# A change to a kernel

A Trainium2 kernel in raw Bass. Each change is traced through the code before it is run; then its result is given, and at the end why.

## The inputs

The reference program's inputs, by name, type and shape:

~~~text
x: float32 [6250, 256]
src: int32 [106250]
dst: int32 [106250]
L0_gnn_W1: float32 [256, 64]
L0_gnn_b1: float32 [64]
L0_gnn_W2: float32 [64, 1024]
L0_gnn_b2: float32 [1024]
L0_ffn_gate_w: float32 [256, 16]
L0_ffn_gate_b: float32 [16]
L0_ffn_w1: float32 [16, 256, 512]
L0_ffn_b1: float32 [16, 512]
L0_ffn_w2: float32 [16, 512, 256]
L0_ffn_b2: float32 [16, 256]
L0_ffn_gamma: float32 [256]
L0_ffn_beta: float32 [256]
~~~

## The kernel

This version passes the check below. Parts that the changes do not touch are left out, as marked.

~~~python
import concourse.bass as bass
from concourse import mybir
from contextlib import ExitStack
P = 128
N, C = 6250, 256
EDGES = 106250
HID = 64
E, F = 16, 512
NT = -(-N // P)
LAST = N - (NT - 1) * P
EPS = 1e-5
EC = EDGES // P
ETAIL = EDGES - EC * P
GC = 32
NCH = 832
NG = NCH // GC
PAD_INDEX = 8191
LO_BITS = 7
BLK = -(-NCH // P)
GT = 7
NGT = NT // GT
CAP = 6400
MT = 114
XROWS = E * CAP
WCOLS = 2 * C * F // P
assert MT * P >= 2 * N + E * (P - 1) and MT % 2 == 0 and N + P <= CAP
assert NG * GC == NCH and NG % 2 == 0 and NGT * GT == NT and NGT % 2 == 1
def build(nc, x, src, dst, gW1, gb1, gW2, gb2, gate_w, gate_b, w1, b1, w2, b2, gamma, beta, out):
    fp32, bf16, fp16 = mybir.dt.float32, mybir.dt.bfloat16, mybir.dt.float16
    i32, u32 = mybir.dt.int32, mybir.dt.uint32
    ALU = mybir.AluOpType
    ACT = mybir.ActivationFunctionType
    AX = mybir.AxisListType
    ds = bass.ds
    ctx = ExitStack()
    with ctx:
        def sb(name, shape, dt):
            return ctx.enter_context(nc.sbuf_tensor(name, shape, dt))
        def sem(name):
            return ctx.enter_context(nc.semaphore(name))
        lo_rows = nc.dram_tensor("lo_rows", (NCH, P), bf16, kind="Internal").ap()
        xs = nc.dram_tensor("xs", (XROWS, C), fp32, kind="Internal").ap()
        ys = nc.dram_tensor("ys", (MT * P, C), fp32, kind="Internal").ap()
        W = sb("W", [P, E * WCOLS], fp32)
        XH = sb("XH", [P, NT, C], fp32)
        RB = 14336
        R = sb("R", [P, RB // 4], fp32)
        def carve(base, start):
            at = [start]
            def take(dims, dt):
                size = {fp32: 4, i32: 4, u32: 4, bf16: 2, fp16: 2}[dt]
                n = size
                for d in dims:
                    n *= d
                n = -(-n // 4) * 4
                v = base[:, at[0] // 4:(at[0] + n) // 4]
                if dt != fp32:
                    v = v.bitcast(dt)
                at[0] += n
                if len(dims) == 2:
                    v = v.rearrange("p (a b) -> p a b", a=dims[0])
                elif len(dims) == 3:
                    v = v.rearrange("p (a b c) -> p a b c", a=dims[0], b=dims[1])
                elif len(dims) == 4:
                    v = v.rearrange("p (a b c d) -> p a b c d", a=dims[0], b=dims[1], c=dims[2])
                return v
            return take, at
        EARLY = 4
        MIDDLE = 9
        take, at = carve(W, EARLY * WCOLS * 4)
        iota_lo = take([P, GC], bf16)
        iota_hi = take([NT, GC], bf16)
# ... lines 73 to 81 left out
        take, at = carve(W, ints)
# ... lines 83 to 86 left out
        take, at = carve(R, 0)
# ... lines 88 to 103 left out
        take, at = carve(W, EARLY * WCOLS * 4)
# ... lines 105 to 107 left out
        take, at = carve(W, MIDDLE * WCOLS * 4)
# ... lines 109 to 113 left out
        take, at = carve(R, 0)
        zrows = take([C], fp32)
        coef = take([4, C], fp32)
        assert at[0] <= RB
        take, at = carve(R, 0)
        X3 = take([2, C], fp32)
        XT3 = take([2, 2, P], fp32)
        H3 = take([2, F], fp32)
        HT3 = take([2, 4, P], fp32)
        O3 = take([2, C], fp32)
        assert at[0] <= RB
        take, at = carve(W, 0)
        picks = [take([GT, 2, C], fp32) for _ in range(2)]
        xn4 = take([2, GT, C], fp32)
        acc4 = take([2, GT, C], fp32)
# ... lines 129 to 142 left out
        ident = sb("ident", [P, P], fp32)
# ... lines 144 to 151 left out
        gateb_bc = sb("gateb_bc", [P, E], fp32)
        gb1_col = sb("gb1_col", [HID, 1], fp32)
        b1T = sb("b1T", [P, E, 4], fp32)
        b2_sb = sb("b2_sb", [E, C], fp32)
        nmr = sb("nmr", [P, NT], fp32)
        rstd = sb("rstd", [P, NT], fp32)
        sd = sb("sd", [P, NT], fp32)
# ... lines 159 to 170 left out
        IDX = sb("IDX", [P, NT, 2], fp32)
        TOPV = sb("TOPV", [P, NT, 2], fp32)
        SLOT = sb("SLOT", [P, NT, 2], fp32)
        WT = sb("WT", [P, 2, NT], fp32)
# ... lines 175 to 188 left out
        tile_e = sb("tile_e", [1, P], i32)
        tile_r = sb("tile_r", [1, P], i32)
        dbase = sb("dbase", [P, E], fp32)
        GM = sb("GM", [P, NT, E], fp32)
        SLOTI = sb("SLOTI", [P, NT, 2], i32)
        PS = ctx.enter_context(nc.psum_tensor("PS", [P, 8, 512], fp32))
        def wt1(e_col, k):
            return W[:, ds(e_col + k * F, F)]
        def wt2(e_col, j):
            return W[:, ds(e_col + 2 * F + j * C, C)]
        def load_expert(eng, e, done):
            eng.dma_start(W[:, e * WCOLS:e * WCOLS + 2 * F],
                          w1[e].rearrange("(p k) f -> p (k f)", k=2)).then_inc(done, 16)
            eng.dma_start(W[:, e * WCOLS + 2 * F:(e + 1) * WCOLS],
                          w2[e].rearrange("(p j) h -> p (j h)", j=4)).then_inc(done, 16)
        weights_in = sem("weights_in")
        late_in = sem("late_in")
        experts_ready = sem("experts_ready")
        wait_mark = sem("wait_mark")
        def linker(eng, signal, start=0):
            state = [start, 0]
            def link(ins):
                state[1] += 1
                ins.then_inc(signal, 1)
                eng.wait_ge(signal, state[0] + state[1])
            def rebase(base):
                state[0], state[1] = base, 0
            link.rebase = rebase
            link.state = state
            return link
        def wait_past(eng, signal, count):
            if not isinstance(count, int) or count > 0:
                eng.wait_ge(signal, count)
        consts_set = sem("consts_set")
        pads_set = sem("pads_set")
        idx_in = sem("idx_in")
        x_loaded = sem("x_loaded")
        small_in = sem("small_in")
# ... lines 227 to 258 left out
        z_done = sem("z_done")
        z_ready = sem("z_ready")
        sig_ready = sem("sig_ready")
        S1_DEG = 0
        S1_ACC = 1
        N_CONSTS = 16
        with nc.Block() as block:
# ... lines 266 to 272 left out
                def const(ins):
                    ins.then_inc(consts_set, 1)
                    made[0] += 1
# ... lines 276 to 302 left out
            def _(sp):
                sp.wait_ge(pads_set, 3)
                for a, b in ((dst, dst_i), (src, src_i)):
                    sp.dma_start(b[:, 0:EC], a[0:EC * P].rearrange("(p c) -> p c", p=P)).then_inc(idx_in, 16)
                    sp.dma_start(b[0:ETAIL, EC:EC + 1],
                                 a[EC * P:EDGES].rearrange("(p c) -> p c", p=ETAIL)).then_inc(idx_in, 16)
                sp.dma_start(XH[:, 0:NT - 1, :],
                             x[0:(NT - 1) * P, :].rearrange("(t p) c -> p t c", p=P)).then_inc(x_loaded, 16)
                sp.dma_start(XH[0:LAST, NT - 1, :], x[(NT - 1) * P:N, :]).then_inc(x_loaded, 16)
                for e in range(EARLY):
                    load_expert(sp, e, weights_in)
                sp.wait_ge(loT_copied, 2)
                sp.dma_start(lo_rows[0:(BLK - 1) * P, :].rearrange("(b q) m -> q b m", q=P),
                             loT[:, 0:BLK - 1, :]).then_inc(lo_stored, 16)
                sp.dma_start(lo_rows[(BLK - 1) * P:NCH, :],
                             loT[0:NCH - (BLK - 1) * P, BLK - 1, :]).then_inc(lo_stored, 16)
                sp.wait_ge(lo_stored, 32)
                def load_lo(g, u):
                    sp.dma_start(lo_bc[:, u, :],
                                 lo_rows[ds(g * GC, GC), :].rearrange("c m -> (c m)").partition_broadcast(P)
                                 ).then_inc(lo_bc_in[u], 16)
                sp.wait_ge(idx_split, 4)
                load_lo(0, 0)
                load_lo(1, 1)
                with sp.Fori(1, NG // 2) as i:
                    for u in range(2):
                        sp.wait_ge(oht_ready, 2 * i + (u - 1))
                        load_lo(2 * i + u, u)
                sp.wait_ge(src_free, NG + 2)
                sp.dma_start(gW2_sb[0:HID, :], gW2).then_inc(gb2_in, 16)
                sp.dma_start(gb2_bc, gb2.partition_broadcast(P)).then_inc(gb2_in, 16)
            @block.scalar
            def _(act):
                act.dma_start(gw_sb[:, :, :], gate_w.rearrange("(p k) e -> p k e", k=2)).then_inc(small_in, 16)
                act.dma_start(gateb_bc[:, :], gate_b.partition_broadcast(P)).then_inc(small_in, 16)
                act.dma_start(gW1_sb[:, :, :], gW1.rearrange("(k p) h -> p k h", p=P)).then_inc(small_in, 16)
                act.dma_start(gb1_col[:, :], gb1.rearrange("(p o) -> p o", o=1)).then_inc(small_in, 16)
                act.dma_start(b1T[:, :, :], b1.rearrange("e (p j) -> p e j", j=4)).then_inc(small_in, 16)
                act.dma_start(b2_sb[:, :], b2).then_inc(small_in, 16)
                act.wait_ge(lo_turned, 1)
                turned = PS[:, 2, :].bitcast(bf16).rearrange("p (b m) -> p b m", m=P)
# ... lines 344 to 369 left out
                act.wait_ge(th_done, 1)
                act.wait_ge(small_in, 96)
                act.activation(th[:, :], PS[0:HID, 3, 0:1], ACT.Relu, bias=gb1_col[:, :],
                               scale=1.0 / N).then_inc(th_bcast, 1)
# ... lines 374 to 378 left out
            def _(pe):
# ... lines 380 to 400 left out
                HC = GC // 2
# ... lines 402 to 411 left out
                def scatter(g, u):
                    pe.wait_ge(weighted_ready, g + 1)
                    for c in range(GC):
                        last = nc.tensor.matmul(PS[:, S1_ACC, 0:2 * NT], oh_lo[:, u, :, c],
                                                weighted[:, u, :, :, c], start=False, stop=False)
                    last.then_inc(src_free, 1)
# ... lines 418 to 429 left out
                for k in range(2):
                    for t in range(NT):
                        last = nc.tensor.matmul(PS[:, 2, k:k + 1], XH[:, t, k * P:(k + 1) * P], wts[:, t:t + 1],
                                                start=(t == 0), stop=(t == NT - 1))
                last.then_inc(v_done, 1)
                pe.wait_ge(v_copied, 1)
                pe.wait_ge(small_in, 96)
                for k in range(2):
                    last = nc.tensor.matmul(PS[0:HID, 3, 0:1], gW1_sb[:, k, :], vcol[:, k:k + 1],
                                            start=(k == 0), stop=(k == 1))
                last.then_inc(th_done, 1)
# ... lines 441 to 447 left out
            def _(dve):
# ... lines 449 to 459 left out
                def onehot(into, part, values, g, size):
                    return nc.vector.tensor_tensor(into, part[:, ds(g * GC, GC)].unsqueeze(1)
                                                   .to_broadcast([P, size, GC]), values, ALU.is_equal)
# ... lines 463 to 487 left out
                PER = 2 * 12
                def select_lo(g, u, turn):
                    dve.wait_ge(lo_bc_in[u], 16 * turn + 16)
                    nc.vector.tensor_scalar(oh_t[:, u, :], lo_bc[:, u, :], iota_p[:, :], None,
                                            ALU.is_equal).then_inc(oht_ready, 1)
# ... lines 493 to 527 left out
                HALF = NG // 4
# ... lines 529 to 544 left out
                link(nc.vector.tensor_tensor(tmpa[:, :], PS[:, S1_ACC, 0:NT], tmpa[:, :], ALU.add))
                link(nc.vector.tensor_tensor(tmpa[:, :], tmpa[:, :], dis[:, :], ALU.add))
                nc.vector.tensor_tensor(wts[:, :], tmpa[:, :], dis[:, :], ALU.mult).then_inc(node_w, 1)
                dve.wait_ge(z_done, 1)
                for q in range(2):
                    ins = nc.vector.tensor_tensor(gb2_bc[:, q * 512:(q + 1) * 512], PS[:, 4 + q, :],
                                                  gb2_bc[:, q * 512:(q + 1) * 512], ALU.add)
# ... lines 552 to 583 left out
        e_ready = sem("e_ready")
        def pairs(eng, body):
            for u in range(2):
                body(u, 0, u, False)
            with eng.Fori(1, NGT // 2) as i:
                for u in range(2):
                    body(2 * i + u, i, u, False)
            body(NGT - 1, NGT // 2, 0, True)
        with nc.Block() as block:
            @block.sync
            def _(sp):
                for e in range(EARLY, MIDDLE):
                    load_expert(sp, e, weights_in)
                def load_x(g, i, u, last):
                    sp.wait_ge(xin_free, g + 1)
                    head = (GT - 1) * P
                    rows = LAST if last else P
                    sp.dma_start(x_in[:, u, 0:GT - 1, :],
                                 x[ds(g * (GT * P), head), :].rearrange("(t p) c -> p t c", p=P)
                                 ).then_inc(xin_in[u], 16)
                    sp.dma_start(x_in[0:rows, u, GT - 1, :], x[ds(g * (GT * P) + head, rows), :]
                                 ).then_inc(xin_in[u], 16)
                pairs(sp, load_x)
                sp.wait_ge(pads_ready, 1)
                sp.wait_ge(zrows_set, 1)
                with sp.Fori(0, E // 2) as e:
                    row = sp.value_load(pad_i[0:1, ds(e, 1)], min_val=0, max_val=XROWS - P)
                    sp.dma_start(xs[ds(row, P), :], zrows).then_inc(pads_in, 16)
                for u in range(2):
                    sp.wait_ge(xn_sent[u], 16 * 2 * GT * (NGT - NGT // 2 if u == 0 else NGT // 2))
                sp.wait_ge(pads_in, 16 * E)
            @block.gpsimd
            def _(pool):
                def send(g, i, u, last):
                    pool.wait_ge(slots_ready, g + 1)
                    pool.sem_inc(wait_mark, 1)
                    for j in range(GT):
                        rows = LAST if last and j == GT - 1 else P
                        for k in range(2):
                            nc.gpsimd.indirect_dma_start(
                                out=xs[:, :], out_offset=bass.IndirectOffsetOnAxis(ap=slot_i[0:rows, u, j, k:k + 1], axis=0),
                                in_=xn[0:rows, u, j, :], in_offset=None).then_inc(xn_sent[u], 16)
                nc.gpsimd.memset(zrows, 0.0).then_inc(zrows_set, 1)
                pairs(pool, send)
            @block.scalar
            def _(act):
                def normalise(g, i, u, last):
                    act.wait_ge(var2, g + 1)
                    act.activation(sd[:, ds(g * GT, GT)], tmpa[:, ds(g * GT, GT)], ACT.Sqrt).then_inc(sd2, 1)
                    act.wait_ge(norm2, g + 1)
                    wait_past(act, xn_sent[u], (16 * 2 * GT) * i)
                    for j in range(GT):
                        row = XH[:, ds(g * GT + j, 1), :].rearrange("p o c -> p (o c)")
                        nc.scalar.activation(xn[:, u, j, :], row, ACT.Identity, bias=nmr[:, ds(g * GT + j, 1)],
                                             scale=rstd[:, ds(g * GT + j, 1)]).then_inc(xn_ready, 1)
                    wait_past(act, logits_done, g + 0)
                    for b in range(4):
                        n = 2 if b < 3 else 1
                        act.wait_ge(turned2, 4 * g + (b + 1))
                        act.activation(xnT[:, 2 * b:2 * b + n], PS[:, b, 0:n * C].rearrange("p (j k m) -> p j k m", j=n, k=2),
                                       ACT.Copy).then_inc(turned2_read, 1)
                pairs(act, normalise)
                act.wait_ge(pads_ready, 1)
                act.wait_ge(zrows_set, 1)
                with act.Fori(E // 2, E) as e:
                    row = act.value_load(pad_i[0:1, ds(e, 1)], min_val=0, max_val=XROWS - P)
                    act.dma_start(xs[ds(row, P), :], zrows).then_inc(pads_in, 16)
                act.wait_ge(d_ready, 1)
                act.activation(sd[:, :], tmpa[:, :], ACT.Exp).then_inc(e_ready, 1)
            @block.tensor
            def _(pe):
                def gate(g, i, u, last):
                    for b in range(4):
                        n = 2 if b < 3 else 1
                        pe.wait_ge(xn_ready, GT * g + (2 * b + n))
                        wait_past(pe, turned2_read, 4 * g + 0)
                        for j in range(n):
                            for k in range(2):
                                last_ins = nc.tensor.transpose(
                                    PS[:, b, j * C + k * P:j * C + (k + 1) * P],
                                    xn[:, u, 2 * b + j, :].rearrange("p (c k) -> p k c", k=2)[:, k, :], ident[:, :])
                        last_ins.then_inc(turned2, 1)
                    pe.wait_ge(turned2_read, 4 * g + 4)
                    wait_past(pe, logits_read, g + 0)
                    for j in range(GT):
                        for k in range(2):
                            last_ins = nc.tensor.matmul(PS[:, 4, j * E:(j + 1) * E], xnT[:, j, k, :], gw_sb[:, k, :],
                                                        start=(k == 0), stop=(k == 1))
                    last_ins.then_inc(logits_done, 1)
                    pe.wait_ge(counted, g + 1)
                    s = cnt_in[:, :, :].rearrange("p j e -> p (j e)")
                    nc.tensor.matmul(PS[:, 5, 0:(GT + 1) * E], upper[:, :], s, start=True, stop=False)
                    for j in range(GT):
                        o = PS[:, 5, (j + 1) * E:(GT + 1) * E].rearrange("p (j e) -> p j e", e=E)
                        last_ins = nc.tensor.matmul(o, onesb[:, :], cnt_in[:, j:j + 1, :].to_broadcast([P, GT - j, E]),
                                                    start=False, stop=(j == GT - 1))
                    last_ins.then_inc(prefixed, 1)
                pairs(pe, gate)
                pe.wait_ge(tab_ready, 1)
                nc.tensor.transpose(PS[0:1, 6, 0:P], et[:, 0:1], ident[:, :])
                nc.tensor.transpose(PS[0:1, 6, P:2 * P], et[:, 1:2], ident[:, :]).then_inc(tab_turned, 1)
            @block.vector
            def _(dve):
# ... lines 687 to 689 left out
                A_STEPS, B_STEPS = 6 + 2, 3 + 1 + 2 + 2 + 4
# ... lines 691 to 800 left out
                link(nc.vector.reciprocal(WT[:, 0, :], tmpb[:, :]))
                link(nc.vector.tensor_tensor(WT[:, 1, :], WT[:, 0, :], sd[:, :], ALU.mult))
        x3_in = [sem("x3_in0"), sem("x3_in1")]
        x_turned = sem("x_turned")
        xt_copied = sem("xt_copied")
        mm1_done = sem("mm1_done")
        h_copied = sem("h_copied")
        h_turned = sem("h_turned")
        relu_act = sem("relu_act")
        relu_dve = sem("relu_dve")
        mm2_done = sem("mm2_done")
        o_copied = sem("o_copied")
        o_sent = [sem("o_sent0"), sem("o_sent1")]
        pool3 = sem("pool3")
        with nc.Block() as block:
            def odd_even(eng, body):
                body(1, 1, 0)
                body(2, 0, 1)
                with eng.Fori(1, (MT - 2) // 2) as i:
                    body(2 * i + 1, 1, i)
                    body(2 * i + 2, 0, i + 1)
            @block.sync
            def _(sp):
                def load(t, u):
                    row = sp.value_load(tile_r[0:1, ds(t, 1)], min_val=0, max_val=XROWS - P)
                    sp.dma_start(X3[:, u, :], xs[ds(row, P), :]).then_inc(x3_in[u], 16)
                def store(t, u):
                    sp.wait_ge(o_copied, t + 3)
                    sp.dma_start(ys[ds(t * P, P), :], O3[:, u, :]).then_inc(o_sent[u], 16)
                load(0, 0)
                load(1, 1)
                sp.wait_ge(x_turned, 1)
                load(2, 0)
                sp.wait_ge(x_turned, 2)
                load(3, 1)
                store(0, 0)
                with sp.Fori(1, MT // 2 - 1) as i:
                    for u in range(2):
                        sp.wait_ge(x_turned, 2 * i + (u + 1))
                        load(2 * i + (u + 2), u)
                        store(2 * i + (u - 1), 1 - u)
                store(MT - 3, 1)
                store(MT - 2, 0)
                store(MT - 1, 1)
                for u in range(2):
                    sp.wait_ge(o_sent[u], 16 * (MT // 2))
            @block.tensor
            def _(pe):
                def turn_x(t, u, half):
                    pe.wait_ge(x3_in[u], 16 * half + 16)
                    cols = X3[:, u, :].rearrange("p (c k) -> p k c", k=2)
                    for k in range(2):
                        last = nc.tensor.transpose(PS[:, u, k * P:(k + 1) * P], cols[:, k, :], ident[:, :])
                    last.then_inc(x_turned, 1)
                def up(t, u, e):
                    pe.wait_ge(xt_copied, t + 1)
                    pe.wait_ge(experts_ready, e + 1)
                    for k in range(2):
                        last = nc.tensor.matmul(PS[:, 2 + u, :], XT3[:, u, k, :], wt1(e * WCOLS, k),
                                                start=(k == 0), stop=(k == 1))
                    last.then_inc(mm1_done, 1)
                def turn_h(t, u):
                    pe.wait_ge(h_copied, t + 1)
                    cols = H3[:, u, :].rearrange("p (c j) -> p j c", j=4)
                    for j in range(4):
                        last = nc.tensor.transpose(PS[:, 4 + j // 2, (j % 2) * P:(j % 2 + 1) * P], cols[:, j, :], ident[:, :])
                    last.then_inc(h_turned, 1)
                def down(t, u, e):
                    pe.wait_ge(relu_act, t + 1)
                    pe.wait_ge(relu_dve, t + 1)
                    pe.wait_ge(o_copied, t + 1)
                    for j in range(4):
                        last = nc.tensor.matmul(PS[:, 6 + u, 0:C], HT3[:, u, j, :], wt2(e * WCOLS, j),
                                                start=(j == 0), stop=(j == 3))
                    last.then_inc(mm2_done, 1)
                def expert_of(t):
                    return pe.value_load(tile_e[0:1, t:t + 1], min_val=0, max_val=E - 1)
                pe.sem_inc(o_copied, 2)
                pe.wait_ge(weights_in, 32 * MIDDLE)
                pe.sem_inc(experts_ready, MIDDLE)
                turn_x(0, 0, 0)
                e_up = expert_of(0)
                turn_x(1, 1, 0)
                up(0, 0, e_up)
                e_next = expert_of(1)
                turn_h(0, 0)
                for t in range(1, MT):
                    u = t % 2
                    e_down, e_up = e_up, e_next
                    if t > 1:
                        pe.wait_ge(h_copied, t - 1)
                    up(t, u, e_up)
                    if t + 1 < MT:
                        pe.wait_ge(xt_copied, t)
                        turn_x(t + 1, 1 - u, (t + 1) // 2)
                    down(t - 1, 1 - u, e_down)
                    if t + 1 < MT:
                        e_next = expert_of(t + 1)
                    turn_h(t, u)
                down(MT - 1, 1, e_up)
            @block.scalar
            def _(act):
                def copy_x(t, u):
                    act.wait_ge(x_turned, t + 1)
                    act.activation(XT3[:, u], PS[:, u, 0:C].rearrange("p (k m) -> p k m", k=2), ACT.Copy
                                   ).then_inc(xt_copied, 1)
                def relu(t, u):
                    act.wait_ge(h_turned, t + 1)
                    e = act.value_load(tile_e[0:1, ds(t, 1)], min_val=0, max_val=E - 1)
                    for j in (0, 1):
                        last = act.activation(HT3[:, u, j, :], PS[:, 4 + j // 2, (j % 2) * P:(j % 2 + 1) * P], ACT.Relu,
                                              bias=b1T[:, ds(e, 1), j])
                    last.then_inc(relu_act, 1)
                copy_x(0, 0)
                copy_x(1, 1)
                relu(0, 0)
                def step(t, u, i):
                    act.wait_ge(mm1_done, t + 0)
                    copy_x(t + 1, 1 - u)
                    wait_past(act, mm2_done, t - 1)
                    relu(t, u)
                odd_even(act, step)
                act.wait_ge(mm2_done, MT - 2)
                relu(MT - 1, 1)
            @block.vector
            def _(dve):
                def copy_h(t, u):
                    dve.wait_ge(mm1_done, t + 1)
                    nc.vector.tensor_copy(H3[:, u, :], PS[:, 2 + u, :]).then_inc(h_copied, 1)
                def relu(t, u):
                    dve.wait_ge(h_turned, t + 1)
                    e = dve.value_load(tile_e[0:1, ds(t, 1)], min_val=0, max_val=E - 1)
                    for j in (2, 3):
                        last = nc.vector.tensor_scalar(HT3[:, u, j, :], PS[:, 4 + j // 2, (j % 2) * P:(j % 2 + 1) * P],
                                                       b1T[:, ds(e, 1), j], 0.0, ALU.add, ALU.max)
                    last.then_inc(relu_dve, 1)
                def copy_o(t, u, half):
                    dve.wait_ge(mm2_done, t + 1)
                    wait_past(dve, o_sent[u], 16 * half)
                    nc.vector.tensor_copy(O3[:, u, :], PS[:, 6 + u, 0:C]).then_inc(o_copied, 1)
                copy_h(0, 0)
                relu(0, 0)
                def step(t, u, i):
                    wait_past(dve, h_turned, t - 1)
                    copy_h(t, u)
                    copy_o(t - 1, 1 - u, i if u == 1 else i - 1)
                    relu(t, u)
                odd_even(dve, step)
                dve.wait_ge(h_turned, MT - 2)
                copy_h(MT - 1, 1)
                copy_o(MT - 2, 0, MT // 2 - 1)
                relu(MT - 1, 1)
                copy_o(MT - 1, 1, MT // 2 - 1)
            @block.gpsimd
            def _(pool):
                for e in range(MIDDLE, E):
                    load_expert(pool, e, late_in)
                    pool.wait_ge(late_in, 32 * (e - MIDDLE + 1))
                    pool.sem_inc(experts_ready, 1)
                link = linker(pool, pool3)
                PER = 2 * 9 + 2
                with pool.Fori(0, NGT) as g:
                    link.rebase(g * PER)
                    tiles = ds(g * GT, GT)
                    for k in range(2):
                        link(nc.gpsimd.tensor_tensor(oh[:, k], iota16[:, :].unsqueeze(1).to_broadcast([P, GT, E]),
                                                     IDX[:, tiles, k:k + 1].to_broadcast([P, GT, E]), ALU.subtract))
                        pool.sem_inc(wait_mark, 1)
                        link(nc.gpsimd.tensor_scalar(oh[:, k], oh[:, k], 0.0, None, ALU.is_equal))
                        link(nc.gpsimd.tensor_tensor(prodq[:, :, :], oh[:, k],
                                                     dbase[:, :].unsqueeze(1).to_broadcast([P, GT, E]), ALU.mult))
                        for half in (8, 4, 2, 1):
                            link(nc.gpsimd.tensor_tensor(prodq[:, :, 0:half], prodq[:, :, 0:half],
                                                         prodq[:, :, half:2 * half], ALU.add))
                        link(nc.gpsimd.tensor_tensor(SLOT[:, tiles, k:k + 1], SLOT[:, tiles, k:k + 1],
                                                     prodq[:, :, 0:1], ALU.add))
                        link(nc.gpsimd.tensor_tensor(oh[:, k], oh[:, k],
                                                     WT[:, k, tiles].unsqueeze(2).to_broadcast([P, GT, E]), ALU.mult))
                    link(nc.gpsimd.tensor_tensor(GM[:, tiles, :], oh[:, 0], oh[:, 1], ALU.add))
                    link(nc.gpsimd.tensor_copy(SLOTI[:, tiles, :], SLOT[:, tiles, :]))
                    assert link.state[1] == PER, link.state
# ... lines 982 to 1001 left out
        def base_bank(u, j):
            return 2 + (j + u) % 6
        def bank_before(u, j):
            earlier = [d for d in range(1, GT + j + 1)
                       if base_bank(u if d <= j else 1 - u, (j - d) % GT) == base_bank(u, j)]
            return earlier[0]
        with nc.Block() as block:
            @block.sync
            def _(sp):
                sp.dma_start(gamma_bc, gamma.partition_broadcast(P)).then_inc(affine_in, 16)
                sp.dma_start(beta_bc, beta.partition_broadcast(P)).then_inc(affine_in, 16)
                def store(g, i, u, last):
                    sp.wait_ge(out_ready, g + 1)
                    full = GT - 1 if last else GT
                    sp.dma_start(out[ds(g * (GT * P), full * P), :].rearrange("(t p) c -> p t c", p=P),
                                 out4[:, u, 0:full]).then_inc(out_sent[u], 16)
                    if last:
                        sp.dma_start(out[(NT - 1) * P:N, :], out4[0:LAST, u, GT - 1, :]).then_inc(out_sent[u], 16)
                pairs(sp, store)
                sp.wait_ge(out_sent[0], 16 * (NGT // 2 + 2))
                sp.wait_ge(out_sent[1], 16 * (NGT // 2))
            @block.gpsimd
            def _(pool):
                def pick(g, i, u, last):
                    wait_past(pool, picks_free, g - 1)
                    nc.gpsimd.tensor_copy(gidx[u], SLOTI[:, ds(g * GT, GT), :].rearrange("p t k -> p (t k)")
                                          ).then_inc(idx_copied, 1)
                    pool.wait_ge(idx_copied, g + 1)
                    pool.sem_inc(wait_mark, 1)
                    for j in range(GT):
                        rows = LAST if last and j == GT - 1 else P
                        for k in range(2):
                            nc.gpsimd.indirect_dma_start(
                                out=picks[u][0:rows, j, k, :], out_offset=None, in_=ys[:, :],
                                in_offset=bass.IndirectOffsetOnAxis(ap=gidx[u][0:rows, 2 * j + k:2 * j + k + 1], axis=0)
                            ).then_inc(picks_in[u], 16)
                pairs(pool, pick)
            @block.scalar
            def _(act):
                def front(g, u):
                    wait_past(act, base_done, GT * (g - 1))
                    act.activation(gm_s[:, u], GM[:, ds(g * GT, GT), :], ACT.Copy).then_inc(gm_copied, 1)
                    for j in range(GT):
                        act.activation(xn4[:, u, j, :], XH[:, ds(g * GT + j, 1), :].rearrange("p o c -> p (o c)"),
                                       ACT.Identity, bias=nmr[:, ds(g * GT + j, 1)],
                                       scale=rstd[:, ds(g * GT + j, 1)]).then_inc(xn4_ready, 1)
                    act.wait_ge(gm_turned, g + 1)
                    act.activation(gmT[0:E, u, 0:4, :], PS[0:E, 0, :].rearrange("p (j m) -> p j m", m=P), ACT.Copy
                                   ).then_inc(gmT_copied, 1)
                    act.activation(gmT[0:E, u, 4:GT, :],
                                   PS[0:E, 1, 0:(GT - 4) * P].rearrange("p (j m) -> p j m", m=P), ACT.Copy
                                   ).then_inc(gmT_copied, 1)
                def back(g, u):
                    act.wait_ge(var4, g + 1)
                    act.activation(sd4[:, u, :], ve4[:, u, :], ACT.Sqrt).then_inc(sd4_ready, 1)
                    act.wait_ge(norm4, g + 1)
                    wait_past(act, y4_free, g - 1)
                    for j in range(GT):
                        act.activation(y4[:, u, j, :], acc4[:, u, j, :], ACT.Identity, bias=nm4[:, u, j:j + 1],
                                       scale=rs4[:, u, j:j + 1]).then_inc(y4_ready, 1)
                front(0, 0)
                front(1, 1)
                back(0, 0)
                front(2, 0)
                back(1, 1)
                with act.Fori(1, NGT // 2) as i:
                    front(2 * i + 1, 1)
                    back(2 * i, 0)
                    front(2 * i + 2, 0)
                    back(2 * i + 1, 1)
                back(NGT - 1, 0)
            @block.tensor
            def _(pe):
                def base(g, i, u, last):
                    pe.wait_ge(gm_copied, g + 1)
                    wait_past(pe, gmT_copied, 2 * g)
                    for j in range(GT):
                        ins = nc.tensor.transpose(PS[0:E, j // 4, (j % 4) * P:(j % 4 + 1) * P], gm_s[:, u, j, :],
                                                  ident[:, :])
                    ins.then_inc(gm_turned, 1)
                    pe.wait_ge(gmT_copied, 2 * g + 2)
                    for j in range(GT):
                        o = PS[:, base_bank(u, j), 0:C]
                        wait_past(pe, base_read, GT * g + (j + 1 - bank_before(u, j)))
                        nc.tensor.matmul(o, gmT[0:E, u, j, :], b2_sb[:, :], start=True, stop=False)
                        pe.wait_ge(xn4_ready, GT * g + (j + 1))
                        nc.tensor.matmul(o, ident[:, :], xn4[:, u, j, :], start=False, stop=True
                                         ).then_inc(base_done, 1)
                pairs(pe, base)
            @block.vector
            def _(dve):
                dve.wait_ge(affine_in, 32)
                def gather_sum(g, u, i):
# ... lines 1095 to 1111 left out
                    dve.wait_ge(acc_step, 2 * g + 1)
                    dve.sem_inc(wait_mark, 1)
                    for j in range(GT):
                        ins = nc.vector.bn_aggr(mv4[:, u, j, :], st4[:, j, :])
# ... lines 1116 to 1118 left out
                def scales(g, u):
                    dve.wait_ge(sd4_ready, g + 1)
                    nc.vector.reciprocal(rs4[:, u, :], sd4[:, u, :]).then_inc(rs4_ready, 1)
                    dve.wait_ge(rs4_ready, g + 1)
                    nc.vector.scalar_tensor_tensor(nm4[:, u, :], mv4[:, u, :, 0], -1.0, rs4[:, u, :],
                                                   ALU.mult, ALU.mult).then_inc(norm4, 1)
# ... lines 1125 to 1148 left out
_INS = ['x', 'src', 'dst', 'L0_gnn_W1', 'L0_gnn_b1', 'L0_gnn_W2', 'L0_gnn_b2', 'L0_ffn_gate_w', 'L0_ffn_gate_b',
        'L0_ffn_w1', 'L0_ffn_b1', 'L0_ffn_w2', 'L0_ffn_b2', 'L0_ffn_gamma', 'L0_ffn_beta']
def kernel(**inputs):
# ... lines 1152 to 1157 left out
    for name in _INS:
        a = _np.ascontiguousarray(inputs[name])
        arrays[f"in_{name}"] = a
        args.append(nc.dram_tensor(f"in_{name}", a.shape, _mybir.dt.from_np(a.dtype), kind="ExternalInput").ap())
    args.append(nc.dram_tensor("out_0", (N, C), _mybir.dt.float32, kind="ExternalOutput").ap())
# ... lines 1163 to 1166 left out
~~~

## The check

Each version is built for the chip and then run in the instruction-level simulator with its race detector on. The run must end, and the outputs must be finite and agree with the reference within bounds. A version can fail by a data race, a semaphore race, a deadlock, NaN or inf, wrong values, a read of memory that it has not written, or a refusal by the build. The simulator fills memory that was never written with NaN and refuses most reads of bytes that still belong to an earlier tile.

## Change 1, to the kernel above

~~~diff
--- before.py
+++ after.py
@@ -23,6 +23,8 @@
 MT = 114
 XROWS = E * CAP
 WCOLS = 2 * C * F // P
+W2COLS = C * F // P
+W1BUFS = 4
 assert MT * P >= 2 * N + E * (P - 1) and MT % 2 == 0 and N + P <= CAP
 assert NG * GC == NCH and NG % 2 == 0 and NGT * GT == NT and NGT % 2 == 1
 def build(nc, x, src, dst, gW1, gb1, gW2, gb2, gate_w, gate_b, w1, b1, w2, b2, gamma, beta, out):
@@ -66,6 +68,7 @@
                 return v
             return take, at
         EARLY = 4
+        EARLY_W2 = EARLY * WCOLS // W2COLS
         MIDDLE = 9
         take, at = carve(W, EARLY * WCOLS * 4)
         iota_lo = take([P, GC], bf16)
@@ -118,10 +121,12 @@
         take, at = carve(R, 0)
         X3 = take([2, C], fp32)
         XT3 = take([2, 2, P], fp32)
-        H3 = take([2, F], fp32)
         HT3 = take([2, 4, P], fp32)
         O3 = take([2, C], fp32)
         assert at[0] <= RB
+        assert E * W2COLS <= MIDDLE * WCOLS and E * W2COLS + W1BUFS * 2 * F <= E * WCOLS
+        take, at = carve(W, E * W2COLS * 4)
+        W1S = take([W1BUFS, 2, F], fp32)
         take, at = carve(W, 0)
         picks = [take([GT, 2, C], fp32) for _ in range(2)]
         xn4 = take([2, GT, C], fp32)
@@ -152,6 +157,7 @@
         gateb_bc = sb("gateb_bc", [P, E], fp32)
         gb1_col = sb("gb1_col", [HID, 1], fp32)
         b1T = sb("b1T", [P, E, 4], fp32)
+        b1_rows = sb("b1_rows", [E * 4, P], fp32)
         b2_sb = sb("b2_sb", [E, C], fp32)
         nmr = sb("nmr", [P, NT], fp32)
         rstd = sb("rstd", [P, NT], fp32)
@@ -192,18 +198,12 @@
         GM = sb("GM", [P, NT, E], fp32)
         SLOTI = sb("SLOTI", [P, NT, 2], i32)
         PS = ctx.enter_context(nc.psum_tensor("PS", [P, 8, 512], fp32))
-        def wt1(e_col, k):
-            return W[:, ds(e_col + k * F, F)]
         def wt2(e_col, j):
-            return W[:, ds(e_col + 2 * F + j * C, C)]
+            return W[:, ds(e_col + j * C, C)]
         def load_expert(eng, e, done):
-            eng.dma_start(W[:, e * WCOLS:e * WCOLS + 2 * F],
-                          w1[e].rearrange("(p k) f -> p (k f)", k=2)).then_inc(done, 16)
-            eng.dma_start(W[:, e * WCOLS + 2 * F:(e + 1) * WCOLS],
-                          w2[e].rearrange("(p j) h -> p (j h)", j=4)).then_inc(done, 16)
+            eng.dma_start(W[:, e * W2COLS:(e + 1) * W2COLS].rearrange("p (j h) -> p j h", j=4),
+                          w2[e].rearrange("(j p) h -> p j h", j=4)).then_inc(done, 16)
         weights_in = sem("weights_in")
-        late_in = sem("late_in")
-        experts_ready = sem("experts_ready")
         wait_mark = sem("wait_mark")
         def linker(eng, signal, start=0):
             state = [start, 0]
@@ -259,6 +259,8 @@
         z_done = sem("z_done")
         z_ready = sem("z_ready")
         sig_ready = sem("sig_ready")
+        b1_turned = sem("b1_turned")
+        b1_copied = sem("b1_copied")
         S1_DEG = 0
         S1_ACC = 1
         N_CONSTS = 16
@@ -309,7 +311,7 @@
                 sp.dma_start(XH[:, 0:NT - 1, :],
                              x[0:(NT - 1) * P, :].rearrange("(t p) c -> p t c", p=P)).then_inc(x_loaded, 16)
                 sp.dma_start(XH[0:LAST, NT - 1, :], x[(NT - 1) * P:N, :]).then_inc(x_loaded, 16)
-                for e in range(EARLY):
+                for e in range(EARLY_W2):
                     load_expert(sp, e, weights_in)
                 sp.wait_ge(loT_copied, 2)
                 sp.dma_start(lo_rows[0:(BLK - 1) * P, :].rearrange("(b q) m -> q b m", q=P),
@@ -337,7 +339,7 @@
                 act.dma_start(gateb_bc[:, :], gate_b.partition_broadcast(P)).then_inc(small_in, 16)
                 act.dma_start(gW1_sb[:, :, :], gW1.rearrange("(k p) h -> p k h", p=P)).then_inc(small_in, 16)
                 act.dma_start(gb1_col[:, :], gb1.rearrange("(p o) -> p o", o=1)).then_inc(small_in, 16)
-                act.dma_start(b1T[:, :, :], b1.rearrange("e (p j) -> p e j", j=4)).then_inc(small_in, 16)
+                act.dma_start(b1_rows[:, :], b1.rearrange("e (j p) -> (e j) p", j=4)).then_inc(small_in, 16)
                 act.dma_start(b2_sb[:, :], b2).then_inc(small_in, 16)
                 act.wait_ge(lo_turned, 1)
                 turned = PS[:, 2, :].bitcast(bf16).rearrange("p (b m) -> p b m", m=P)
@@ -432,8 +434,9 @@
                         last = nc.tensor.matmul(PS[:, 2, k:k + 1], XH[:, t, k * P:(k + 1) * P], wts[:, t:t + 1],
                                                 start=(t == 0), stop=(t == NT - 1))
                 last.then_inc(v_done, 1)
+                pe.wait_ge(small_in, 96)
+                nc.tensor.transpose(PS[:, 7, 0:E * 4], b1_rows[:, :], ident[0:E * 4, 0:E * 4]).then_inc(b1_turned, 1)
                 pe.wait_ge(v_copied, 1)
-                pe.wait_ge(small_in, 96)
                 for k in range(2):
                     last = nc.tensor.matmul(PS[0:HID, 3, 0:1], gW1_sb[:, k, :], vcol[:, k:k + 1],
                                             start=(k == 0), stop=(k == 1))
@@ -545,6 +548,9 @@
                 link(nc.vector.tensor_tensor(tmpa[:, :], PS[:, S1_ACC, 0:NT], tmpa[:, :], ALU.add))
                 link(nc.vector.tensor_tensor(tmpa[:, :], tmpa[:, :], dis[:, :], ALU.add))
                 nc.vector.tensor_tensor(wts[:, :], tmpa[:, :], dis[:, :], ALU.mult).then_inc(node_w, 1)
+                dve.wait_ge(b1_turned, 1)
+                nc.vector.tensor_copy(b1T[:, :, :], PS[:, 7, 0:E * 4].rearrange("p (e j) -> p e j", j=4)
+                                      ).then_inc(b1_copied, 1)
                 dve.wait_ge(z_done, 1)
                 for q in range(2):
                     ins = nc.vector.tensor_tensor(gb2_bc[:, q * 512:(q + 1) * 512], PS[:, 4 + q, :],
@@ -592,7 +598,7 @@
         with nc.Block() as block:
             @block.sync
             def _(sp):
-                for e in range(EARLY, MIDDLE):
+                for e in range(EARLY_W2, E):
                     load_expert(sp, e, weights_in)
                 def load_x(g, i, u, last):
                     sp.wait_ge(xin_free, g + 1)
@@ -801,11 +807,10 @@
                 link(nc.vector.reciprocal(WT[:, 0, :], tmpb[:, :]))
                 link(nc.vector.tensor_tensor(WT[:, 1, :], WT[:, 0, :], sd[:, :], ALU.mult))
         x3_in = [sem("x3_in0"), sem("x3_in1")]
+        w1_in = [sem(f"w1_in{b}") for b in range(W1BUFS)]
         x_turned = sem("x_turned")
         xt_copied = sem("xt_copied")
         mm1_done = sem("mm1_done")
-        h_copied = sem("h_copied")
-        h_turned = sem("h_turned")
         relu_act = sem("relu_act")
         relu_dve = sem("relu_dve")
         mm2_done = sem("mm2_done")
@@ -813,150 +818,131 @@
         o_sent = [sem("o_sent0"), sem("o_sent1")]
         pool3 = sem("pool3")
         with nc.Block() as block:
-            def odd_even(eng, body):
-                body(1, 1, 0)
-                body(2, 0, 1)
-                with eng.Fori(1, (MT - 2) // 2) as i:
-                    body(2 * i + 1, 1, i)
-                    body(2 * i + 2, 0, i + 1)
             @block.sync
             def _(sp):
-                def load(t, u):
-                    row = sp.value_load(tile_r[0:1, ds(t, 1)], min_val=0, max_val=XROWS - P)
-                    sp.dma_start(X3[:, u, :], xs[ds(row, P), :]).then_inc(x3_in[u], 16)
-                def store(t, u):
-                    sp.wait_ge(o_copied, t + 3)
-                    sp.dma_start(ys[ds(t * P, P), :], O3[:, u, :]).then_inc(o_sent[u], 16)
-                load(0, 0)
-                load(1, 1)
-                sp.wait_ge(x_turned, 1)
-                load(2, 0)
-                sp.wait_ge(x_turned, 2)
-                load(3, 1)
-                store(0, 0)
-                with sp.Fori(1, MT // 2 - 1) as i:
-                    for u in range(2):
-                        sp.wait_ge(x_turned, 2 * i + (u + 1))
-                        load(2 * i + (u + 2), u)
-                        store(2 * i + (u - 1), 1 - u)
-                store(MT - 3, 1)
-                store(MT - 2, 0)
-                store(MT - 1, 1)
+                def load(t):
+                    row = sp.value_load(tile_r[0:1, t:t + 1], min_val=0, max_val=XROWS - P)
+                    sp.dma_start(X3[:, t % 2, :], xs[ds(row, P), :]).then_inc(x3_in[t % 2], 16)
+                def load_w1(t):
+                    e = sp.value_load(tile_e[0:1, t:t + 1], min_val=0, max_val=E - 1)
+                    sp.dma_start(W1S[:, t % W1BUFS].rearrange("p k f -> p (k f)"),
+                                 w1[ds(e, 1)].rearrange("o (p k) f -> p (o k f)", k=2)).then_inc(w1_in[t % W1BUFS], 16)
+                def store(t):
+                    sp.wait_ge(o_copied, t + 1)
+                    sp.dma_start(ys[t * P:(t + 1) * P, :], O3[:, t % 2, :]).then_inc(o_sent[t % 2], 16)
+                load(0)
+                load_w1(0)
+                load(1)
+                for t in range(1, W1BUFS):
+                    load_w1(t)
+                for t in range(MT):
+                    if t + 2 < MT:
+                        sp.wait_ge(x_turned, t + 1)
+                        load(t + 2)
+                    if t + W1BUFS < MT:
+                        sp.wait_ge(mm1_done, t + 1)
+                        load_w1(t + W1BUFS)
+                    if t >= 2:
+                        store(t - 2)
+                store(MT - 2)
+                store(MT - 1)
                 for u in range(2):
                     sp.wait_ge(o_sent[u], 16 * (MT // 2))
             @block.tensor
             def _(pe):
-                def turn_x(t, u, half):
-                    pe.wait_ge(x3_in[u], 16 * half + 16)
+                def turn_x(t):
+                    u = t % 2
+                    pe.wait_ge(x3_in[u], 16 * (t // 2 + 1))
+                    if t >= 2:
+                        pe.wait_ge(xt_copied, t - 1)
                     cols = X3[:, u, :].rearrange("p (c k) -> p k c", k=2)
                     for k in range(2):
                         last = nc.tensor.transpose(PS[:, u, k * P:(k + 1) * P], cols[:, k, :], ident[:, :])
                     last.then_inc(x_turned, 1)
-                def up(t, u, e):
+                def up(t):
+                    u, b = t % 2, t % W1BUFS
                     pe.wait_ge(xt_copied, t + 1)
-                    pe.wait_ge(experts_ready, e + 1)
-                    for k in range(2):
-                        last = nc.tensor.matmul(PS[:, 2 + u, :], XT3[:, u, k, :], wt1(e * WCOLS, k),
-                                                start=(k == 0), stop=(k == 1))
+                    pe.wait_ge(w1_in[b], 16 * (t // W1BUFS + 1))
+                    if t >= 2:
+                        pe.wait_ge(relu_act, t - 1)
+                        pe.wait_ge(relu_dve, t - 1)
+                    for j in range(4):
+                        for k in range(2):
+                            last = nc.tensor.matmul(PS[:, 2 + u, j * P:(j + 1) * P], W1S[:, b, k, j * P:(j + 1) * P],
+                                                    XT3[:, u, k, :], start=(k == 0), stop=(k == 1))
                     last.then_inc(mm1_done, 1)
-                def turn_h(t, u):
-                    pe.wait_ge(h_copied, t + 1)
-                    cols = H3[:, u, :].rearrange("p (c j) -> p j c", j=4)
-                    for j in range(4):
-                        last = nc.tensor.transpose(PS[:, 4 + j // 2, (j % 2) * P:(j % 2 + 1) * P], cols[:, j, :], ident[:, :])
-                    last.then_inc(h_turned, 1)
-                def down(t, u, e):
+                def down(t, e):
+                    u = t % 2
                     pe.wait_ge(relu_act, t + 1)
                     pe.wait_ge(relu_dve, t + 1)
-                    pe.wait_ge(o_copied, t + 1)
+                    if t >= 2:
+                        pe.wait_ge(o_copied, t - 1)
                     for j in range(4):
-                        last = nc.tensor.matmul(PS[:, 6 + u, 0:C], HT3[:, u, j, :], wt2(e * WCOLS, j),
+                        last = nc.tensor.matmul(PS[:, 6 + u, 0:C], HT3[:, u, j, :], wt2(e * W2COLS, j),
                                                 start=(j == 0), stop=(j == 3))
                     last.then_inc(mm2_done, 1)
                 def expert_of(t):
                     return pe.value_load(tile_e[0:1, t:t + 1], min_val=0, max_val=E - 1)
-                pe.sem_inc(o_copied, 2)
-                pe.wait_ge(weights_in, 32 * MIDDLE)
-                pe.sem_inc(experts_ready, MIDDLE)
-                turn_x(0, 0, 0)
-                e_up = expert_of(0)
-                turn_x(1, 1, 0)
-                up(0, 0, e_up)
-                e_next = expert_of(1)
-                turn_h(0, 0)
-                for t in range(1, MT):
-                    u = t % 2
-                    e_down, e_up = e_up, e_next
-                    if t > 1:
-                        pe.wait_ge(h_copied, t - 1)
-                    up(t, u, e_up)
+                pe.wait_ge(weights_in, 16 * E)
+                turn_x(0)
+                e_next = expert_of(0)
+                for t in range(MT):
+                    up(t)
                     if t + 1 < MT:
-                        pe.wait_ge(xt_copied, t)
-                        turn_x(t + 1, 1 - u, (t + 1) // 2)
-                    down(t - 1, 1 - u, e_down)
-                    if t + 1 < MT:
-                        e_next = expert_of(t + 1)
-                    turn_h(t, u)
-                down(MT - 1, 1, e_up)
+                        turn_x(t + 1)
+                    if t >= 1:
+                        e_down, e_next = e_next, expert_of(t)
+                        down(t - 1, e_down)
+                down(MT - 1, e_next)
             @block.scalar
             def _(act):
-                def copy_x(t, u):
+                def copy_x(t):
+                    u = t % 2
                     act.wait_ge(x_turned, t + 1)
+                    if t >= 2:
+                        act.wait_ge(mm1_done, t - 1)
                     act.activation(XT3[:, u], PS[:, u, 0:C].rearrange("p (k m) -> p k m", k=2), ACT.Copy
                                    ).then_inc(xt_copied, 1)
-                def relu(t, u):
-                    act.wait_ge(h_turned, t + 1)
-                    e = act.value_load(tile_e[0:1, ds(t, 1)], min_val=0, max_val=E - 1)
+                def relu(t, e):
+                    u = t % 2
+                    act.wait_ge(mm1_done, t + 1)
+                    if t >= 2:
+                        act.wait_ge(mm2_done, t - 1)
                     for j in (0, 1):
-                        last = act.activation(HT3[:, u, j, :], PS[:, 4 + j // 2, (j % 2) * P:(j % 2 + 1) * P], ACT.Relu,
+                        last = act.activation(HT3[:, u, j, :], PS[:, 2 + u, j * P:(j + 1) * P], ACT.Relu,
                                               bias=b1T[:, ds(e, 1), j])
                     last.then_inc(relu_act, 1)
-                copy_x(0, 0)
-                copy_x(1, 1)
-                relu(0, 0)
-                def step(t, u, i):
-                    act.wait_ge(mm1_done, t + 0)
-                    copy_x(t + 1, 1 - u)
-                    wait_past(act, mm2_done, t - 1)
-                    relu(t, u)
-                odd_even(act, step)
-                act.wait_ge(mm2_done, MT - 2)
-                relu(MT - 1, 1)
+                copy_x(0)
+                for t in range(MT):
+                    e = act.value_load(tile_e[0:1, t:t + 1], min_val=0, max_val=E - 1)
+                    if t + 1 < MT:
+                        copy_x(t + 1)
+                    relu(t, e)
             @block.vector
             def _(dve):
-                def copy_h(t, u):
+                def relu(t, e):
+                    u = t % 2
                     dve.wait_ge(mm1_done, t + 1)
-                    nc.vector.tensor_copy(H3[:, u, :], PS[:, 2 + u, :]).then_inc(h_copied, 1)
-                def relu(t, u):
-                    dve.wait_ge(h_turned, t + 1)
-                    e = dve.value_load(tile_e[0:1, ds(t, 1)], min_val=0, max_val=E - 1)
+                    if t >= 2:
+                        dve.wait_ge(mm2_done, t - 1)
                     for j in (2, 3):
-                        last = nc.vector.tensor_scalar(HT3[:, u, j, :], PS[:, 4 + j // 2, (j % 2) * P:(j % 2 + 1) * P],
+                        last = nc.vector.tensor_scalar(HT3[:, u, j, :], PS[:, 2 + u, j * P:(j + 1) * P],
                                                        b1T[:, ds(e, 1), j], 0.0, ALU.add, ALU.max)
                     last.then_inc(relu_dve, 1)
-                def copy_o(t, u, half):
+                def copy_o(t):
+                    u = t % 2
                     dve.wait_ge(mm2_done, t + 1)
-                    wait_past(dve, o_sent[u], 16 * half)
+                    if t >= 2:
+                        dve.wait_ge(o_sent[u], 16 * (t // 2))
                     nc.vector.tensor_copy(O3[:, u, :], PS[:, 6 + u, 0:C]).then_inc(o_copied, 1)
-                copy_h(0, 0)
-                relu(0, 0)
-                def step(t, u, i):
-                    wait_past(dve, h_turned, t - 1)
-                    copy_h(t, u)
-                    copy_o(t - 1, 1 - u, i if u == 1 else i - 1)
-                    relu(t, u)
-                odd_even(dve, step)
-                dve.wait_ge(h_turned, MT - 2)
-                copy_h(MT - 1, 1)
-                copy_o(MT - 2, 0, MT // 2 - 1)
-                relu(MT - 1, 1)
-                copy_o(MT - 1, 1, MT // 2 - 1)
+                for t in range(MT):
+                    e = dve.value_load(tile_e[0:1, t:t + 1], min_val=0, max_val=E - 1)
+                    relu(t, e)
+                    if t >= 1:
+                        copy_o(t - 1)
+                copy_o(MT - 1)
             @block.gpsimd
             def _(pool):
-                for e in range(MIDDLE, E):
-                    load_expert(pool, e, late_in)
-                    pool.wait_ge(late_in, 32 * (e - MIDDLE + 1))
-                    pool.sem_inc(experts_ready, 1)
                 link = linker(pool, pool3)
                 PER = 2 * 9 + 2
                 with pool.Fori(0, NGT) as g:
~~~

### Trace

1. The hunks, in order.
- Constants: `W2COLS` = 256*512/128 = 1024, `W1BUFS` = 4, `EARLY_W2` = 4*2048/1024 = 8.
- Carving: `H3` leaves R. `W1S` is carved in W at column 16*1024 = 16384.
- New tensor `b1_rows` [64, 128]. `wt1`, `late_in` and `experts_ready` go, and `load_expert` loads only w2 as (j p).
- New semaphores `b1_turned` and `b1_copied`.
- Block 1: w2 loads for 0..7, a DMA into `b1_rows`, a PE transpose into bank 7, and a DVE copy into `b1T`.
- Block 2: w2 loads for 8..15.
- Block 3: fully unrolled on SP, PE, ACT and DVE. w1 is streamed through four slots, `up` writes the hidden tile already transposed into bank 2+u, and `turn_h`/`copy_h` are gone. The two `relu` bodies read bank 2+u. Pool loses its expert loads.

2. W regions. Experts 0..7 fill columns 0..8191, and the scratch starts at `EARLY * WCOLS` = 8192, so they do not meet. Experts 8..15 fill 8192..16383, inside the old block-2 range 8192..18431. `W1S` takes 4*2*512 = 4096 columns, 16384..20479. It crosses column 18432, where block-2 scratch begins, but it is written only in block 3. The old Pool loads wrote 18432..32767 in that same block, so that area already had to be dead there. Closed.

3. R in bytes: X3 2048, XT3 2048, HT3 4096, O3 2048, total 10240 of 14336. `b1_rows` adds 512 bytes per partition, a small growth.

4. Do the layouts agree? `cols[:, k, :]` gives XT3[p,k,m] = X[m, 2p+k]. `W1S` holds w1[2p+k, f] through `(p k)`. The product `W1S[:, b, k, j*P:(j+1)*P]` transposed times `XT3[:, u, k, :]` puts H[m, j*128+p] at partition p, column j*128+m. `b1_rows` is `(e j) p`, so its transpose is [p, 4e+j] and `b1T[p,e,j]` = b1[e, j*128+p]. w2 is `(j p) h -> p j h`, with row j*128+p at column e*1024+j*256, which matches `wt2`. The values agree.

5. Accumulation in bank 2+u. Four groups share the bank, each with `start=(k == 0)`. By the Trainium skill's PSUM page, a start clears bits over the whole bank, not data. Group j=0 has both of its matmuls issued before group j=1 starts, and no earlier group accumulates again. Closed by the loop order, j outside k.

6. Block 1. `small_in` still gets six DMAs, 96. The transpose takes in_ [64,128] and identity [64,64] to [128,64] fp32 in PSUM, which is legal. PE issues `v_done`, waits `small_in`, transposes, then waits `v_copied`. DVE waits `b1_turned` after `node_w`. Could DVE be the engine that owes `v_copied`? Its printed next wait after `node_w` was `z_done`, which follows the gW1 matmul, so `v_copied` cannot come later on DVE. There is no cycle. Whether bank 7 has a reader in the left-out lookup lines cannot be seen. `b1T` is read only in block 3.

7. `weights_in`: 8 + 8 loads of 16 make 256, and PE waits `16 * E` = 256, the full total. Closed.

8. `load_w1`: the destination [128, 1024] is contiguous. The source merges `(o k f)` with o of size 1 and stride 131072. The element counts agree. Whether the builder folds a size-1 dim of foreign stride is not shown. The maximum e is 15, in bounds. `tile_e` was already read in block 3, and SP is a new reader of it after the block boundary.

9. Slots. At t=0, SP waits `x_turned` 1, loads X 2 into slot 0, waits `mm1_done` 1 and loads w1 4 into slot 0. At t=50 it waits `mm1_done` 51 and loads 54 into slot 2, last read by `up(50)`. PE `up(54)` waits `w1_in[2]` >= 16*14 = 224, and tiles 2, 6, ..., 54 are 14 loads. Only one load per semaphore is in flight. For X3, `load(52)` follows `x_turned` 51, and `turn_x(52)` waits 16*27 with 27 loads. The last `load_w1` is 113, at t=109.

10. Deadlock? PE runs up(0), turn_x(1), up(1), turn_x(2), down(0), up(2), turn_x(3), down(1). ACT runs copy_x(0), copy_x(1), relu(0), copy_x(2), relu(1).
- `copy_x(2)` needs `x_turned` 3 and `mm1_done` 1, and both precede `down(0)`. `down(1)` needs `relu(1)`, whose needs `mm1_done` 2 and `x_turned` 3 are met.
- `up(50)` needs `relu_act` 49 and `relu_dve` 49, that is relu(48), which `down(48)` in trip 49 already required.
- DVE `copy_o(50)` needs `o_sent[0]` >= 400, which is stores 0..48 (25). Store 48 is issued in SP trip 50, after `mm1_done` 51, which precedes `down(50)`.
- At the end, `copy_o(113)` waits 16*56, and store 111 is issued in trip 113. The final wait is 16*57 on each.
No cycle.

11. Reuse of the other buffers.
- HT3[u]: `relu(t)` on both engines waits `mm2_done` t-1.
- XT3[u]: `copy_x` waits `mm1_done` t-1.
- Bank u: `turn_x` waits `xt_copied` t-1.
- Bank 6+u: `down` waits `o_copied` t-1.
- Bank 2+u: PE against readers is closed by both relu semaphores.

12. What orders the two readers of bank 2+u? In the old code ACT read `PS[:, 4 + j // 2, ...]` for j 0,1, which is bank 4, and DVE read it for j 2,3, which is bank 5. Now ACT reads `PS[:, 2 + u, j * P:(j + 1) * P]` at columns 0..255 and DVE reads the same expression at columns 256..511 of the same bank, on all 128 partitions. At t=0 both wait `mm1_done` 1. At t=50 both wait `mm1_done` 51 and `mm2_done` 49. ACT never waits `relu_dve` and DVE never waits `relu_act`. ACT is usually held back by `copy_x(t + 1)`, which waits `x_turned` t+2, but no edge puts DVE's two reads before that.

13. Do disjoint columns or read-only access excuse this? The Trainium skill's PSUM page says no. A ScalarE read together with a VectorE read in one bank × quadrant raises the collision error even at disjoint columns, and the readers can get wrong data. Every other pair of printed block-3 accesses by two engines to one bank is ordered by a semaphore or kept in separate banks. This pair is not, in any of the 114 tiles.

14. Weighing. Layouts, counts, slots and progress all close. The open fault is the unordered ACT/DVE pair on bank 2+u, present from the first tile. It fails as a bank conflict if the detector counts reads against reads. Smaller doubts are bank 7 in block 1 and the `(o k f)` merge. The forecast is a PSUM bank conflict between the two relus. Should it pass instead, the riskiest new access is the streamed `W1S` slot, closed by `sp.wait_ge(mm1_done, t + 1)`.

Verdict before the run: it fails with a data race (chance of passing: 42 in 100).

### Result

The version failed with a data race.

~~~text
PsumBankConflict: PSUM bank conflict (core 0): Activation READ(PS) and the earlier DVE READ(PS) both use PSUM bank 2, partitions 0-31, and nothing orders them: the earlier instruction is DVE instruction #839 and engine Activation is only synchronized with DVE instructions through #837.
Prior Instruction I-16545 : DVE TensorScalarPtr out=[dt.float32@R_set+1408:[[3584, 128], [1, 128]]] in=[dt.float32@PS_set+1408:[[4096, 128], [1, 128]], dt.float32@b1T_set:R[DVE_tmp_16550][[64, 128], [4, 1]], 0] op0=AluOpType.add reverse0=False op1=AluOpType.max reverse1=False apply_transpose=False is_tensor_scalar_addr=False is_scalar_tensor_tensor=False is_tensor_tensor_scan=False negate_second_output=False  update:S[relu_dve]++1
Current Instruction I-13356 : ACT Activation out=[dt.float32@R_set+1024:[[3584, 128], [1, 128]]] in=[dt.float32@PS_set+1024:[[4096, 128], [1, 128]], dt.float32@b1T_set:R[Activation_tmp_13354][[64, 128], [4, 1]], 1, 0] func=ActivationFunctionType.Relu 
~~~

## Trying a fix

Step 12 found it. DVE #839 reads `PS_set+1408`, bank 2 column 384 (j=3); Activation reads `PS_set+1024`, column 0 (j=0), and is synchronized only through #837. Separate banks for the readers cure both parities, and banks 4 and 5 lost their block-3 users with `turn_h`.

~~~diff
--- before.py
+++ after.py
@@ -869,5 +869,5 @@
                     for j in range(4):
                         for k in range(2):
-                            last = nc.tensor.matmul(PS[:, 2 + u, j * P:(j + 1) * P], W1S[:, b, k, j * P:(j + 1) * P],
+                            last = nc.tensor.matmul(PS[:, 2 + u + 2 * (j // 2), j * P:(j + 1) * P], W1S[:, b, k, j * P:(j + 1) * P],
                                                     XT3[:, u, k, :], start=(k == 0), stop=(k == 1))
                     last.then_inc(mm1_done, 1)
@@ -927,5 +927,5 @@
                         dve.wait_ge(mm2_done, t - 1)
                     for j in (2, 3):
-                        last = nc.vector.tensor_scalar(HT3[:, u, j, :], PS[:, 2 + u, j * P:(j + 1) * P],
+                        last = nc.vector.tensor_scalar(HT3[:, u, j, :], PS[:, 4 + u, j * P:(j + 1) * P],
                                                        b1T[:, ds(e, 1), j], 0.0, ALU.add, ALU.max)
                     last.then_inc(relu_dve, 1)
~~~

ACT now reads bank 2+u and DVE bank 4+u, so the relus share none. `up` fills both before `mm1_done`, and its waits on `relu_act` and `relu_dve` cover reuse. Columns stay the same, each accumulation pair stays together, and no count or space total moves. The remaining risk is a fault that the stopped run hid, in later tiles or the last block; the traced waits make that unlikely. Chance of passing: 88 in 100.

The patched version passed the check.

The run confirms that the two changed lines together pass the check; the patched version was not run on a chip, and neither hunk was tried alone. The patch cures the fault: each `relu` body drains a bank of its own, and no wait is added. It gives up no overlap that the change made, only the packing of a tile's four j groups into one bank. A wait by one `relu` on the other's semaphore would also order the reads, but the two drains would then take turns.

## Why change 1 failed

The deciding rule is in the Trainium skill's PSUM page and in the message: two engines may not access one bank and quadrant together, reads included, disjoint columns included. Before the change, `PS[:, 4 + j // 2, ...]` protected the readers by giving Scalar bank 4 and Vector bank 5. A chip would be harmed if the reads overlap, with the collision error and wrong data; not run.

The trace in hindsight. Steps 12 and 13 decided it, and both hold.

Recounted: the carve sums, the 256 of `weights_in`, the slot counts at t = 50 and t = 109, and the `o_sent` totals hold.

Step 6 left a possible bank 7 reader in the omitted lookup lines, and step 8 left the `(o k f)` merge open. The patched version keeps both, so under the check they are settled. Step 2 took the deadness of the region above column 18432 from the old Pool loads. Step 14 hedged at 42 although no printed wait closed the fault.

To carry over. When a change packs sub-tiles that two engines drain from two PSUM banks into one, look for a semaphore between the two readers, since disjoint columns and read-only access do not excuse a shared bank and quadrant.
